# Mamba block with group norm, causal attention and an expert mixture

A Trainium2 kernel in raw Bass, and a series of changes to it. Each change is traced through the code, then its result is given.

A first block loads the weights by DMA and builds masks, selection matrices and constant columns in SBUF. In a second block each of the five engines runs its own `Fori` loop over the `B` batches: the tensor engine does the matmuls and transposes into the eight banks of `ps`, the vector engine scans, reduces and normalises, the scalar engine copies and applies activations, gpsimd forms the `read` products and the reciprocal roots, and the sync engine moves data. Order between engines comes from `Signal` objects, each holding one semaphore and a stride `per`, the amount added to it in a batch. A wait names a batch and a count, and `at` turns them into `batch * per + count`. Inside the loops, waits with count 0 refer to earlier batches and guard the reuse of buffers such as `xs` and `x_out`.

## The inputs

The reference program's inputs, by name, type and shape:

~~~text
x: float32 [8, 64, 32, 32]
L0_conv_W_in: float32 [64, 256]
L0_conv_conv_w: float32 [128, 2]
L0_conv_conv_b: float32 [128]
L0_conv_W_x: float32 [128, 36]
L0_conv_W_dt: float32 [4, 128]
L0_conv_b_dt: float32 [128]
L0_conv_A_log: float32 [128, 16]
L0_conv_D: float32 [128]
L0_conv_W_out: float32 [128, 64]
L0_conv_gn_gamma: float32 [64]
L0_conv_gn_beta: float32 [64]
L1_attn_w_attn: float32 [64, 192]
L1_attn_w_proj: float32 [64, 64]
L1_ffn_router_w: float32 [64, 8]
L1_ffn_router_b: float32 [8]
L1_ffn_expert_w: float32 [8, 64, 64]
L1_ffn_expert_b: float32 [8, 64]
~~~

## The kernel

This version passes the check below. Parts that the changes do not touch are left out, as marked.

~~~python
from contextlib import ExitStack
import concourse.bass as bass
from concourse import mybir
F32 = mybir.dt.float32
BF16 = mybir.dt.bfloat16
ALU = mybir.AluOpType
ACT = mybir.ActivationFunctionType
AX = mybir.AxisListType
P = 128
BANK = 512
MASKED = -1e30
GN_EPS = 1e-5
LN_EPS = 1e-5
class Signal:
    def __init__(self, ctx, nc, name, per):
        self.sem = ctx.enter_context(nc.semaphore(name))
        self.per = per
    def at(self, batch, count):
        return batch * self.per + count
def mamba_attention_moe(nc, x, W_in, conv_w, conv_b, W_x, W_dt, b_dt, A_log, D, W_out, gn_gamma, gn_beta,
                        w_attn, w_proj, router_w, router_b, expert_w, expert_b, out):
    B, C, HH, WW = x.shape
    T = HH * WW
    DI = W_in.shape[1] // 2
    R = W_dt.shape[0]
    NS = (W_x.shape[1] - R) // 2
    E = router_w.shape[1]
    H = 8
    DH = C // H
    G = 4
    CG = C // G
    TB = T // P
    NH = T // BANK
    QB = BANK // P
    CH = P // NS
    NJ = DI // CH
    NG = 4
    JG = NJ // NG
    GW = P // NG
    SCALE = float(DH) ** -0.5
    K1 = C + 32
    KQ = 9 * DH + 3
    QUAD = 4
# ... lines 44 to 46 left out
    qk_parts_dram = nc.dram_tensor("qk_parts_dram", (3, P, T), BF16, kind="Internal").ap()
    max_parts_dram = nc.dram_tensor("max_parts_dram", (3 * H, T), BF16, kind="Internal").ap()
    with ExitStack() as ctx:
        def sb(name, shape, dt=F32):
            return ctx.enter_context(nc.sbuf_tensor(name, shape, dt))
        ps = ctx.enter_context(nc.psum_tensor("ps", [P, 8, BANK], F32))
        def banks(n, k=1):
            return ps[:, n:n + k, :].rearrange("p a b -> p (a b)")
        w_conv = sb("w_conv", [P, DI])
        w_z = sb("w_z", [P, DI])
# ... lines 57 to 79 left out
        pick = sb("pick", [96, JG, NS, CH], BF16)
        fold = sb("fold", [P, JG, GW])
        state_sum = sb("state_sum", [P, CH])
        minus_half = sb("minus_half", [P, TB])
# ... lines 84 to 116 left out
        xn_t = sb("xn_t", [K1, T])
        v_aug = sb("v_aug", [P, TB, H, GW])
        q_stack = sb("q_stack", [P, H, T], BF16)
        k_stack = sb("k_stack", [P, H, T], BF16)
# ... lines 121 to 134 left out
        weights_in = ctx.enter_context(nc.semaphore("weights_in"))
        masks_built = ctx.enter_context(nc.semaphore("masks_built"))
        dve_setup = ctx.enter_context(nc.semaphore("dve_setup"))
        pe_setup = ctx.enter_context(nc.semaphore("pe_setup"))
        act_setup = ctx.enter_context(nc.semaphore("act_setup"))
        pool_chain = ctx.enter_context(nc.semaphore("pool_chain"))
        LOADS = 20 + NS
        setup_dmas = [0]
        with nc.Block() as block:
            @block.sync
            def _(sp):
                sp.wait_ge(dve_setup, 5)
                def load(dst, src, strided=False):
                    sp.dma_start(dst, src, allow_slow_non_contiguous=strided).then_inc(weights_in, 16)
                    setup_dmas[0] += 1
                load(w_conv[0:C, :], W_in[:, 0:DI])
                load(w_conv[C:2 * C, :], W_in[:, 0:DI])
                load(w_z[0:C, :], W_in[:, DI:2 * DI])
                load(conv_rows[:, :], conv_w.rearrange("(a d) k -> a (d k)", a=1).to_broadcast([P, 2 * DI]))
                load(conv_bias[:, :], conv_b.rearrange("(d a) -> d a", a=1))
                load(w_x[:, :], W_x[:, :])
                load(w_x_dt_t[:, :], W_x[:, 0:R].rearrange("d r -> r d"), strided=True)
                load(w_dt[:, :], W_dt[:, :])
                load(dt_bias[:, :], b_dt.rearrange("(d a) -> d a", a=1))
                for n in range(NS):
                    load(a_scale[n * CH:(n + 1) * CH, :], A_log[:, n].rearrange("(j e) -> e j", e=CH), strided=True)
                load(d_skip[:, :], D.rearrange("(d a) -> d a", a=1))
                load(w_out[:, :], W_out[:, :])
                load(gn_gamma_half[:, :], gn_gamma.rearrange("(d a) -> d a", a=1))
                load(gn_beta_half[:, :], gn_beta.rearrange("(d a) -> d a", a=1))
                load(w_qk[0:C, :], w_attn[:, 0:2 * C])
                load(w_v[0:C, :], w_attn[:, 2 * C:3 * C])
                load(w_o[:, :], w_proj[:, :])
                load(w_router[0:C, :], router_w[:, :])
                load(w_router[C:C + 1, :], router_b.rearrange("(a e) -> a e", a=1))
                load(w_expert[0:C, :, :], expert_w.rearrange("e d c -> d e c"))
                load(w_expert[C:C + 1, :, :], expert_b.rearrange("(a e) c -> a e c", a=1))
                assert setup_dmas[0] == LOADS
            @block.vector
            def _(dve):
                dve.memset(w_z[C:P, :], 0.0).then_inc(dve_setup, 1)
                dve.memset(w_qk[C:K1, :], 0.0).then_inc(dve_setup, 1)
                dve.memset(w_v[C:K1, :], 0.0).then_inc(dve_setup, 1)
                dve.memset(w_router[C:K1, :], 0.0).then_inc(dve_setup, 1)
                dve.memset(w_expert[C:K1, :, :], 0.0).then_inc(dve_setup, 1)
                dve.memset(xn_t[C:K1, :], 1.0).then_inc(dve_setup, 1)
                dve.memset(xs[C:2 * C, 0:1], 0.0).then_inc(dve_setup, 1)
                dve.memset(v_aug[:, :, :, DH:GW], 1.0).then_inc(dve_setup, 1)
                dve.memset(k_stack[64:96, :, :], 1.0).then_inc(dve_setup, 1)
                dve.memset(minus_half[:, :], -0.5).then_inc(dve_setup, 1)
                dve.memset(expert_start[:, :, :], 1.0).then_inc(dve_setup, 1)
                dve.wait_ge(dve_setup, 11)
                dve.memset(expert_start[:, :, 0:1], 0.0).then_inc(dve_setup, 1)
                dve.wait_ge(weights_in, 16 * LOADS)
                conv_k = conv_rows[:, :].rearrange("p (d k) -> p k d", k=2)
                for rows, tap in ((slice(0, C), 1), (slice(C, 2 * C), 0)):
                    dve.scalar_tensor_tensor(w_conv[rows, :], w_conv[rows, :], 0.5, conv_k[rows, tap, :],
                                             ALU.mult, ALU.mult).then_inc(dve_setup, 1)
                for t in (w_z[0:C, :], conv_bias[:, :], gn_gamma_half[:, :], gn_beta_half[:, :]):
                    dve.tensor_scalar(t, t, 0.5, None, ALU.mult).then_inc(dve_setup, 1)
                for k in range(2):
                    cols = w_x[:, R + k * NS:R + (k + 1) * NS]
                    dve.tensor_copy(w_bc[:, k, :, :], cols.unsqueeze(2).to_broadcast([P, NS, CH]))\
                       .then_inc(dve_setup, 1)
                dve.wait_ge(pe_setup, 1)
                dve.tensor_copy(w_dt_full[:, :], ps[:, 0, 0:DI]).then_inc(dve_setup, 1)
                dve.wait_ge(act_setup, 1)
                dve.tensor_scalar(a_scale[:, :], a_scale[:, :], -1.0, None, ALU.mult).then_inc(dve_setup, 1)
                dve.wait_ge(masks_built, 1)
                for q in range(JG):
                    dve.tensor_copy(fold[:, q, q * CH:(q + 1) * CH], state_sum[:, :]).then_inc(dve_setup, 1)
            @block.scalar
            def _(act):
                act.wait_ge(weights_in, 16 * LOADS)
                act.activation(a_scale[:, :], a_scale[:, :], ACT.Exp).then_inc(act_setup, 1)
            @block.tensor
            def _(pe):
                pe.wait_ge(weights_in, 16 * LOADS)
                pe.matmul(ps[:, 0, 0:DI], w_x_dt_t[:, :], w_dt[:, :], start=True, stop=True).then_inc(pe_setup, 1)
            @block.gpsimd
            def _(pool):
                step = [0]
                def then(ins):
                    ins.then_inc(pool_chain, 1)
                    step[0] += 1
                    pool.wait_ge(pool_chain, step[0])
                def diagonal(tile, pattern, base, fill=1.0, op=ALU.not_equal, mult=1):
                    then(pool.affine_select(out=tile, in_=tile, pattern=pattern, compare_op=op, fill=fill,
                                            base=base, channel_multiplier=mult))
                then(pool.memset(state_sum[:, :], 0.0))
                then(pool.memset(fold[:, :, :], 0.0))
                for n in range(NS):
                    diagonal(state_sum[:, :], [[-1, CH]], -CH * n)
                pool.memset(ident[:, :], 0.0).then_inc(masks_built, 1)
                then(pool.memset(ident_bf[:, :], 0.0))
                pool.wait_ge(masks_built, 1)
                diagonal(ident[:, :], [[-1, P]], 0)
                diagonal(ident_bf[:, :], [[-1, P]], 0)
                then(pool.memset(pick[:, :, :, :], 0.0))
                for part_row in range(3):
                    diagonal(pick[:, :, :, :], [[-CH, JG], [0, NS], [-1, CH]], -32 * part_row)
                then(pool.memset(mask_q[:, :], 0.0))
                diagonal(mask_q[:, :], [[-1, P]], 0, MASKED, ALU.is_ge)
                then(pool.memset(mask_k[:, :], 0.0))
                diagonal(mask_k[:, :], [[1, P]], 0, MASKED, ALU.is_ge, -1)
                then(pool.memset(group_mean[:, :, :], 1.0 / CG))
                diagonal(group_mean[:, :, :], [[-CG, G], [0, CG]], 0, 0.0, ALU.is_ge)
                diagonal(group_mean[:, :, :], [[CG, G], [0, CG]], CG - 1, 0.0, ALU.is_ge, -1)
        def signal(name, per):
            return Signal(ctx, nc, name, per)
        x_in = signal("x_in", 32)
        dt_rows_in = signal("dt_rows_in", 16 * 3 * NG)
        u_rows_in = signal("u_rows_in", 16 * 3 * NG)
        qk_parts_out = signal("qk_parts_out", 16 * 3)
        stacks_in = signal("stacks_in", 16 * 18)
        max_t_out = signal("max_t_out", 16)
        max_in = signal("max_in", 16)
        out_stored = signal("out_stored", 16)
        conv_ps = signal("conv_ps", 1)
        z_ps = signal("z_ps", 1)
        dt_ps = signal("dt_ps", 1)
        bc_ps = signal("bc_ps", 2)
        dt_rep = signal("dt_rep", NJ)
        u_rep = signal("u_rep", NJ)
        folded = signal("folded", JG)
        out_ps = signal("out_ps", 1)
        gn_ps = signal("gn_ps", 1)
        t1_ps = signal("t1_ps", 1)
        xnt_ps = signal("xnt_ps", 2)
        qk_ps = signal("qk_ps", 1)
        v_ps = signal("v_ps", 1)
        SCORE_STEPS = [(i, h, 4 if i < QB else 2) for i in range(TB) for h in range(0, H, 4 if i < QB else 2)]
        scores_ps = signal("scores_ps", len(SCORE_STEPS))
        max_t_ps = signal("max_t_ps", 1)
        GROUPS = [(quad, half) for quad in range(H // QUAD) for half in range(NH)]
        KEY_STEPS = [(n, quad, half, j) for n, (quad, half) in enumerate(GROUPS) for j in range(QB * (half + 1))]
        LAST_STEP = [max(s for s, ks in enumerate(KEY_STEPS) if ks[0] == n) for n in range(len(GROUPS))]
# ... lines 272 to 278 left out
        x_out_ps = signal("x_out_ps", 1)
        silu_parts = signal("silu_parts", 2)
        z_tanh_done = signal("z_tanh_done", 1)
        softplus_steps = signal("softplus_steps", 3)
        b_copied = signal("b_copied", 1)
        c_copied = signal("c_copied", 1)
        high_parts = signal("high_parts", 3)
        mid_parts = signal("mid_parts", 3)
        decayed = signal("decayed", NJ)
        gn_parts = signal("gn_parts", 2)
        t1_copied = signal("t1_copied", 1)
        squared = signal("squared", 2)
        xnt_copied = signal("xnt_copied", 2)
        exped = signal("exped", 2 * len(KEY_STEPS))
        acc_copied = signal("acc_copied", len(GROUPS))
        attn_t_copied = signal("attn_t_copied", 1)
        gate_exped = signal("gate_exped", 1)
        x_out_copied = signal("x_out_copied", 1)
        xc_ready = signal("xc_ready", 1)
        z_ready = signal("z_ready", 1)
        relued = signal("relued", 1)
        dt_ready = signal("dt_ready", 1)
        u_ready = signal("u_ready", 1)
        rests = signal("rests", 3)
        low_parts = signal("low_parts", 3)
        driven = signal("driven", NJ)
        scanned = signal("scanned", NJ)
        skipped = signal("skipped", 1)
        y_ready = signal("y_ready", 1)
        gn_chain = signal("gn_chain", 9)
        gn_bias = signal("gn_bias", 1)
        gn_gated = signal("gn_gated", 1)
        x1_ready = signal("x1_ready", 1)
        ln_chain = signal("ln_chain", 6)
        centred = signal("centred", 2)
        ln_var = signal("ln_var", 2)
        xn_ready = signal("xn_ready", 2)
        v_copied = signal("v_copied", 1)
        row_maxed = signal("row_maxed", len(SCORE_STEPS))
        max_chain = signal("max_chain", 3)
        max_parts_ready = signal("max_parts_ready", 1)
        max_t_copied = signal("max_t_copied", 1)
        den_ready = signal("den_ready", len(GROUPS))
        attn_ready = signal("attn_ready", len(GROUPS))
        t2_ready = signal("t2_ready", 1)
        gate_chain = signal("gate_chain", 15)
        gate_centred = signal("gate_centred", 1)
        weighted = signal("weighted", TB)
        combined = signal("combined", TB)
        x2_ready = signal("x2_ready", 1)
        read_out = signal("read_out", NJ)
        gn_rstd = signal("gn_rstd", 1)
        ln_rstd = signal("ln_rstd", 2)
        def chunk(k):
            g, q = k % NG, k // NG
            return g, q, JG * g + q
        def halves(n):
            return slice(n * BANK, (n + 1) * BANK)
        def tokens(i):
            return slice(i * P, (i + 1) * P)
        def dt_bank(k):
            return 0 if k % 2 == 0 else 4
        held = {}
        for name in ("pe", "dve"):
            held[name] = ctx.enter_context(nc.semaphore(f"held_{name}"))
        def hold(engine, name):
            engine.sem_inc(held[name])
        with nc.Block() as block:
            @block.sync
            def _(sp):
                with sp.Fori(0, B) as b:
                    sp.wait_ge(x1_ready.sem, x1_ready.at(b, 0))
                    sp.dma_start(xs[0:C, :], xr[b, :, :]).then_inc(x_in.sem, 16)
                    sp.dma_start(xs[C:2 * C, 1:T], xr[b, :, 0:T - 1]).then_inc(x_in.sem, 16)
                    for rows, arrived, first, n in ((dt_rows, dt_rows_in, 0, 0), (u_rows, u_rows_in, 3, 1)):
                        for p, parts in enumerate((high_parts, mid_parts, low_parts)):
                            sp.wait_ge(parts.sem, parts.at(b, n + 1))
                            for g in range(NG):
                                sp.dma_start(rows[32 * p:32 * (p + 1), g, :], part[first + p][GW * g:GW * (g + 1), :])\
                                  .then_inc(arrived.sem, 16)
                    for p, parts in enumerate((high_parts, mid_parts, low_parts)):
                        sp.wait_ge(parts.sem, parts.at(b, 3))
                        sp.dma_start(qk_parts_dram[p, :, :], part[p][:, :]).then_inc(qk_parts_out.sem, 16)
                    sp.wait_ge(qk_parts_out.sem, qk_parts_out.at(b, 48))
                    for p in range(3):
                        for r in range(3):
                            rows = slice(DH * (3 * p + r), DH * (3 * p + r + 1))
                            sp.dma_start(q_stack[rows, :, :],
                                         qk_parts_dram[p, 0:C, :].rearrange("(h d) t -> d h t", d=DH))\
                              .then_inc(stacks_in.sem, 16)
                            sp.dma_start(k_stack[rows, :, :],
                                         qk_parts_dram[r, C:2 * C, :].rearrange("(h d) t -> d h t", d=DH))\
                              .then_inc(stacks_in.sem, 16)
                    sp.wait_ge(max_t_copied.sem, max_t_copied.at(b, 1))
                    sp.dma_start(max_parts_dram[:, :], max_t[:, :]).then_inc(max_t_out.sem, 16)
                    sp.wait_ge(max_t_out.sem, max_t_out.at(b, 16))
                    sp.dma_start(q_stack[KQ - 3:KQ, :, :],
                                 max_parts_dram.rearrange("(r h) t -> r h t", h=H)).then_inc(max_in.sem, 16)
                    sp.wait_ge(x_out_copied.sem, x_out_copied.at(b, 1))
                    sp.dma_start(outr[b, :, :], x_out).then_inc(out_stored.sem, 16)
                sp.wait_ge(out_stored.sem, out_stored.at(B, 0))
            @block.gpsimd
            def _(pool):
                with pool.Fori(0, B) as b:
                    pool.wait_ge(c_copied.sem, c_copied.at(b, 1))
                    for k in range(NJ):
                        pool.wait_ge(scanned.sem, scanned.at(b, k + 1))
                        if k >= 2 * NG:
                            pool.wait_ge(folded.sem, folded.at(b, k // NG - 1))
                        pool.tensor_tensor(read[:, k % (2 * NG), :], state[:, k % 2, :], c_rep[:, :], ALU.mult)\
                            .then_inc(read_out.sem, 1)
                    pool.wait_ge(gn_chain.sem, gn_chain.at(b, 7))
                    pool.tensor_tensor(gn_v[:, 1:2], gn_v[:, 0:1], minus_half[0:C, 0:1], ALU.pow)\
                        .then_inc(gn_rstd.sem, 1)
                    for n in range(2):
                        pool.wait_ge(ln_var.sem, ln_var.at(b, n + 1))
                        pool.tensor_tensor(ln_s[:, 4, :], ln_s[:, 3, :], minus_half[:, :], ALU.pow)\
                            .then_inc(ln_rstd.sem, 1)
            @block.scalar
            def _(act):
                with act.Fori(0, B) as b:
# ... lines 400 to 414 left out
                    act.copy(c_rep[:, :], banks(2, 2)).then_inc(c_copied.sem, 1)
                    act.wait_ge(qk_parts_out.sem, qk_parts_out.at(b, 0))
                    for n, (src, ready) in enumerate(((dt, dt_ready), (u, u_ready))):
                        act.wait_ge(ready.sem, ready.at(b, 1))
# ... lines 419 to 436 left out
                    def norm(n):
                        act.wait_ge(centred.sem, centred.at(b, n + 1))
                        act.activation(xsq[:, :, :], xcen[:, :, :], ACT.Square).then_inc(squared.sem, 1)
                        if n == 0:
                            act.copy(t1[:, :, :], banks(3).rearrange("p (i c) -> p i c", c=C))\
                               .then_inc(t1_copied.sem, 1)
                        act.wait_ge(xnt_ps.sem, xnt_ps.at(b, n + 1))
                        act.copy(xn_t[0:C, :], banks(4 - n, 2)[0:C, :]).then_inc(xnt_copied.sem, 1)
# ... lines 445 to 450 left out
                    def copy_sums(n):
                        act.wait_ge(values_added.sem, values_added.at(b, LAST_STEP[n] + 1))
                        if n >= 2:
                            act.wait_ge(heads_t_ps.sem, heads_t_ps.at(b, n - 1))
                        act.copy(acc_sb[:, n % 2, :], banks(6 + n % 2)).then_inc(acc_copied.sem, 1)
# ... lines 456 to 472 left out
                    act.wait_ge(x_out_ps.sem, x_out_ps.at(b, 1))
                    act.wait_ge(out_stored.sem, out_stored.at(b, 0))
                    act.copy(x_out, banks(0, 2)[0:C, :]).then_inc(x_out_copied.sem, 1)
            @block.vector
            def _(dve):
                with dve.Fori(0, B) as b:
# ... lines 479 to 499 left out
                    def make_drive(k):
                        dve.wait_ge(u_rep.sem, u_rep.at(b, k + 1))
                        if k >= 3:
                            dve.wait_ge(scanned.sem, scanned.at(b, k - 2))
                        dve.tensor_tensor(drive[:, k % 3, :], banks(2, 2), b_rep[:, :], ALU.mult)\
                           .then_inc(driven.sem, 1)
# ... lines 506 to 508 left out
                        if k + 1 < NJ:
                            make_drive(k + 1)
                        dve.wait_ge(decayed.sem, decayed.at(b, k + 1))
                        dve.wait_ge(driven.sem, driven.at(b, k + 1))
                        if k >= 2:
                            dve.wait_ge(read_out.sem, read_out.at(b, k - 1))
                        dve.tensor_tensor_scan(state[:, k % 2, :], decay[:, k % 2, :], drive[:, k % 3, :], 0.0,
                                               ALU.mult, ALU.add).then_inc(scanned.sem, 1)
                    dve.wait_ge(folded.sem, folded.at(b, JG))
                    dve.scalar_tensor_tensor(y_skip, xc[:, :], d_skip[:, :], banks(6, 2), ALU.mult, ALU.add)\
                       .then_inc(skipped.sem, 1)
                    dve.wait_ge(skipped.sem, skipped.at(b, 1))
                    dve.tensor_tensor(y, y_skip, z_gate[:, :], ALU.mult).then_inc(y_ready.sem, 1)
                    dve.wait_ge(out_ps.sem, out_ps.at(b, 1))
                    for h in range(NH):
                        dve.bn_stats(gn_stats[:, h, :], ps[0:C, h, :]).then_inc(gn_chain.sem, 1)
                    dve.wait_ge(gn_chain.sem, gn_chain.at(b, 2))
                    hold(dve, "dve")
                    dve.bn_aggr(gn_mv[:, :], gn_stats[:, :, :]).then_inc(gn_chain.sem, 1)
                    dve.wait_ge(gn_chain.sem, gn_chain.at(b, 3))
                    dve.scalar_tensor_tensor(gn_mv[:, 1:2], gn_mv[:, 0:1], gn_mv[:, 0:1], gn_mv[:, 1:2],
                                             ALU.mult, ALU.add).then_inc(gn_chain.sem, 1)
                    dve.wait_ge(gn_ps.sem, gn_ps.at(b, 1))
                    dve.tensor_copy(gn_group[:, :], ps[0:C, 2, 0:2]).then_inc(gn_chain.sem, 1)
                    dve.wait_ge(gn_chain.sem, gn_chain.at(b, 5))
                    mean, mean_sq = gn_group[:, 0:1], gn_group[:, 1:2]
                    dve.scalar_tensor_tensor(gn_v[:, 3:4], mean, mean, mean_sq, ALU.mult, ALU.subtract)\
                       .then_inc(gn_chain.sem, 1)
                    dve.wait_ge(gn_chain.sem, gn_chain.at(b, 6))
                    dve.tensor_scalar(gn_v[:, 0:1], gn_v[:, 3:4], -1.0, GN_EPS, ALU.mult, ALU.add)\
                       .then_inc(gn_chain.sem, 1)
                    dve.wait_ge(gn_rstd.sem, gn_rstd.at(b, 1))
                    dve.tensor_tensor(gn_v[:, 2:3], gn_v[:, 1:2], gn_gamma_half[:, :], ALU.mult)\
                       .then_inc(gn_chain.sem, 1)
                    dve.wait_ge(gn_chain.sem, gn_chain.at(b, 8))
# ... lines 544 to 549 left out
                    dve.wait_ge(gn_gated.sem, gn_gated.at(b, 1))
                    dve.tensor_tensor(x1[:, :], x1[:, :], xs[0:C, :], ALU.add).then_inc(x1_ready.sem, 1)
                    def norm(n, src):
                        dve.tensor_reduce(ln_s[:, 0, :], src, AX.X, ALU.add).then_inc(ln_chain.sem, 1)
# ... lines 554 to 572 left out
                    dve.wait_ge(v_ps.sem, v_ps.at(b, 1))
                    dve.tensor_copy(v_aug[:, :, :, 0:DH], banks(2).rearrange("p (i h d) -> p i h d", h=H, d=DH))\
                       .then_inc(v_copied.sem, 1)
                    dve.wait_ge(mid_parts.sem, mid_parts.at(b, 3))
# ... lines 577 to 584 left out
                    dve.wait_ge(row_maxed.sem, row_maxed.at(b, len(SCORE_STEPS)))
                    dve.tensor_copy(max_parts[:, :, 0, :], row_max[:, :, :]).then_inc(max_chain.sem, 1)
                    dve.wait_ge(max_chain.sem, max_chain.at(b, 1))
                    dve.tensor_tensor(max_rest[:, 0, :, :], row_max[:, :, :], max_parts[:, :, 0, :], ALU.subtract)\
                       .then_inc(max_chain.sem, 1)
                    dve.wait_ge(max_chain.sem, max_chain.at(b, 2))
                    dve.tensor_copy(max_parts[:, :, 1, :], max_rest[:, 0, :, :]).then_inc(max_chain.sem, 1)
                    dve.wait_ge(max_chain.sem, max_chain.at(b, 3))
                    dve.tensor_tensor(max_parts[:, :, 2, :], max_rest[:, 0, :, :], max_parts[:, :, 1, :],
                                      ALU.subtract).then_inc(max_parts_ready.sem, 1)
                    dve.wait_ge(max_t_ps.sem, max_t_ps.at(b, 1))
                    dve.tensor_copy(max_t[:, :], banks(0).bitcast(BF16)[0:3 * H, :]).then_inc(max_t_copied.sem, 1)
                    for n, (quad, half) in enumerate(GROUPS):
                        dve.wait_ge(heads_t_ps.sem, heads_t_ps.at(b, n + 1))
                        heads = banks(4 + n % 2).rearrange("p (i h d) -> p i h d", i=QB, d=GW)
                        blocks, hs = slice(half * QB, (half + 1) * QB), slice(quad * QUAD, (quad + 1) * QUAD)
                        dve.reciprocal(den[:, blocks, hs], heads[:, :, :, DH]).then_inc(den_ready.sem, 1)
                        dve.wait_ge(den_ready.sem, den_ready.at(b, n + 1))
                        out_heads = attn[:, blocks, :].rearrange("p i (h d) -> p i h d", d=DH)[:, :, hs, :]
                        dve.tensor_tensor(out_heads, heads[:, :, :, 0:DH],
                                          den[:, blocks, hs].unsqueeze(3).to_broadcast([P, QB, QUAD, DH]),
                                          ALU.mult).then_inc(attn_ready.sem, 1)
                    dve.wait_ge(proj_ps.sem, proj_ps.at(b, 1))
# ... lines 608 to 616 left out
                    def then(ins):
                        step[0] += 1
                        ins.then_inc(gate_chain.sem, 1)
                        dve.wait_ge(gate_chain.sem, gate_chain.at(b, step[0]))
                    def flat(t):
                        return t.rearrange("p i e -> p (i e)")
                    def per_expert(t):
                        return t.unsqueeze(2).to_broadcast([P, TB, E])
                    dve.wait_ge(router_ps.sem, router_ps.at(b, 1))
                    logits = banks(5)[:, 0:TB * E].rearrange("p (i e) -> p i e", e=E)
# ... lines 627 to 659 left out
            def _(pe):
                with pe.Fori(0, B) as b:
                    pe.wait_ge(x_in.sem, x_in.at(b, 32))
                    pe.wait_ge(x_out_copied.sem, x_out_copied.at(b, 0))
                    for h in range(NH):
                        last = pe.matmul(ps[:, h, :], w_conv[:, :], xs[:, halves(h)], start=True, stop=True)
# ... lines 666 to 680 left out
                    def replicate(k, bank, rows):
                        g, q, _ = chunk(k)
                        for h in range(NH):
                            last = pe.matmul(ps[:, bank + h, :], pick[:, q, :, :].rearrange("p n e -> p (n e)"),
                                             rows[:, g, halves(h)], start=True, stop=True)
                        return last
                    def fold_round(q):
                        pe.wait_ge(read_out.sem, read_out.at(b, NG * (q + 1)))
                        for h in range(NH):
                            for g in range(NG):
                                k = NG * q + g
                                last = pe.matmul(ps[GW * g:GW * (g + 1), 6 + h, :], fold[:, q, :],
                                                 read[:, k % (2 * NG), halves(h)], start=(q == 0), stop=(q == JG - 1))
                        last.then_inc(folded.sem, 1)
# ... lines 695 to 700 left out
                        else:
                            pe.wait_ge(decayed.sem, decayed.at(b, k - 1))
                        replicate(k, dt_bank(k), dt_rows).then_inc(dt_rep.sem, 1)
                        if k == 0:
                            pe.wait_ge(u_rows_in.sem, u_rows_in.at(b, 16 * 3 * NG))
                            pe.wait_ge(c_copied.sem, c_copied.at(b, 1))
                        else:
                            pe.wait_ge(driven.sem, driven.at(b, k))
                        replicate(k, 2, u_rows).then_inc(u_rep.sem, 1)
                        if k >= NG + 1 and k % NG == 1:
                            fold_round(k // NG - 1)
                    fold_round(JG - 1)
                    pe.wait_ge(y_ready.sem, y_ready.at(b, 1))
                    for h in range(NH):
                        last = pe.matmul(ps[0:C, h, :], w_out[:, :], y[:, halves(h)], start=True, stop=True)
                    last.then_inc(out_ps.sem, 1)
                    pe.wait_ge(gn_chain.sem, gn_chain.at(b, 4))
                    hold(pe, "pe")
                    pe.matmul(ps[0:C, 2, 0:2], group_mean[:, :, :].rearrange("p g c -> p (g c)"), gn_mv[:, :],
                              start=True, stop=True).then_inc(gn_ps.sem, 1)
                    def to_tokens(src, dst):
                        for i in range(TB):
                            last = pe.transpose(dst[:, i * C:(i + 1) * C], src[:, tokens(i)], ident[0:C, 0:C])
                        return last
                    def to_channels(src, dst):
                        for i in range(TB):
                            last = pe.transpose(dst[0:C, tokens(i)], src[:, i, :], ident[:, :])
                        return last
                    pe.wait_ge(x1_ready.sem, x1_ready.at(b, 1))
                    hold(pe, "pe")
                    to_tokens(x1, banks(3)).then_inc(t1_ps.sem, 1)
                    pe.wait_ge(xn_ready.sem, xn_ready.at(b, 1))
                    hold(pe, "pe")
                    to_channels(xn, banks(4, 2)).then_inc(xnt_ps.sem, 1)
                    pe.wait_ge(xnt_copied.sem, xnt_copied.at(b, 1))
                    for h in range(NH):
                        last = pe.matmul(ps[:, h, :], w_qk[:, :], xn_t[:, halves(h)], start=True, stop=True)
                    last.then_inc(qk_ps.sem, 1)
                    for i in range(TB):
                        last = pe.matmul(ps[:, 2, i * C:(i + 1) * C], xn_t[:, tokens(i)], w_v[:, :],
                                         start=True, stop=True)
                    last.then_inc(v_ps.sem, 1)
                    pe.wait_ge(stacks_in.sem, stacks_in.at(b, 16 * 18))
                    pe.wait_ge(v_copied.sem, v_copied.at(b, 1))
                    for s, (i, h0, nh) in enumerate(SCORE_STEPS):
                        if s >= 2:
                            pe.wait_ge(row_maxed.sem, row_maxed.at(b, s - 1))
                        per_head = BANK // BANK if nh == 4 else 2
                        for hh in range(nh):
                            bank = 4 * (s % 2) + hh * per_head
                            for h in range(i // QB + 1):
                                diagonal = h == i // QB
                                w = P * (i % QB + 1) if diagonal else BANK
                                last = pe.matmul(ps[:, bank + h, 0:w], q_stack[0:9 * DH, h0 + hh, tokens(i)],
                                                 k_stack[0:9 * DH, h0 + hh, h * BANK:h * BANK + w],
                                                 start=True, stop=not diagonal)
                                if diagonal:
# ... lines 758 to 765 left out
                    def add_values(s):
                        n, quad, half, j = KEY_STEPS[s]
                        lo = max(0, j * P - half * BANK)
                        pe.wait_ge(exped.sem, exped.at(b, 2 * s + 2))
                        if n >= 2 and j == 0:
                            pe.wait_ge(acc_copied.sem, acc_copied.at(b, n - 1))
                        for hq in range(QUAD):
                            last = pe.matmul(ps[GW * hq:GW * (hq + 1), 6 + n % 2, lo:BANK],
                                             v_aug[:, j, quad * QUAD + hq, :],
                                             probs[:, (2 * s + hq // 2) % 4, hq % 2, 0:BANK - lo],
                                             start=(j == 0), stop=(j == QB * (half + 1) - 1))
                        last.then_inc(values_added.sem, 1)
                    def heads_to_tokens(n):
                        pe.wait_ge(acc_copied.sem, acc_copied.at(b, n + 1))
                        if n >= 2:
                            pe.wait_ge(attn_ready.sem, attn_ready.at(b, n - 1))
                        for i in range(QB):
                            last = pe.transpose(ps[:, 4 + n % 2, tokens(i)], acc_sb[:, n % 2, tokens(i)], ident[:, :])
                        last.then_inc(heads_t_ps.sem, 1)
# ... lines 785 to 792 left out
                            for hh in range(2):
                                head = quad * QUAD + 2 * pair + hh
                                bank = 2 * (m % 2) + hh
                                diagonal = lo == j * P
                                last = pe.matmul(ps[:, bank, 0:w], k_stack[0:KQ, head, tokens(j)],
                                                 q_stack[0:KQ, head, lo:lo + w], start=True, stop=not diagonal)
                                if diagonal:
                                    last = pe.matmul(ps[:, bank, 0:P], ident_bf[:, :], mask_k[:, :],
                                                     start=False, stop=True)
                            last.then_inc(weights_ps.sem, 1)
                        if s > 0:
                            add_values(s - 1)
                        if n > 0 and s == LAST_STEP[n - 1] + 3:
                            heads_to_tokens(n - 1)
                    add_values(len(KEY_STEPS) - 1)
                    heads_to_tokens(len(GROUPS) - 1)
                    pe.wait_ge(attn_ready.sem, attn_ready.at(b, len(GROUPS)))
                    hold(pe, "pe")
                    to_channels(attn, banks(0, 2)).then_inc(attn_t_ps.sem, 1)
                    pe.wait_ge(attn_t_copied.sem, attn_t_copied.at(b, 1))
                    for i in range(TB):
                        last = pe.matmul(ps[:, 2, i * C:(i + 1) * C], attn_t[:, tokens(i)], w_o[:, :],
                                         start=True, stop=True)
                    last.then_inc(proj_ps.sem, 1)
                    pe.wait_ge(xn_ready.sem, xn_ready.at(b, 2))
                    hold(pe, "pe")
                    to_channels(xn, banks(3, 2)).then_inc(xnt_ps.sem, 1)
                    pe.wait_ge(xnt_copied.sem, xnt_copied.at(b, 2))
                    for i in range(TB):
                        last = pe.matmul(ps[:, 5, i * E:(i + 1) * E], xn_t[:, tokens(i)], w_router[:, :],
                                         start=True, stop=True)
                    last.then_inc(router_ps.sem, 1)
                    for i in range(TB):
                        if i >= 2:
                            pe.wait_ge(weighted.sem, weighted.at(b, i - 1))
                        pe.matmul(ps[:, 6 + i % 2, :], xn_t[:, tokens(i)], w_expert[:, :, :].rearrange("p e c -> p (e c)"),
                                  start=True, stop=True).then_inc(expert_ps.sem, 1)
                    pe.wait_ge(x2_ready.sem, x2_ready.at(b, 1))
                    hold(pe, "pe")
                    to_channels(moe_out, banks(0, 2)).then_inc(x_out_ps.sem, 1)
_INS = ["x", "L0_conv_W_in", "L0_conv_conv_w", "L0_conv_conv_b", "L0_conv_W_x", "L0_conv_W_dt", "L0_conv_b_dt",
        "L0_conv_A_log", "L0_conv_D", "L0_conv_W_out", "L0_conv_gn_gamma", "L0_conv_gn_beta", "L1_attn_w_attn",
        "L1_attn_w_proj", "L1_ffn_router_w", "L1_ffn_router_b", "L1_ffn_expert_w", "L1_ffn_expert_b"]
def kernel(**inputs):
# ... lines 837 to 841 left out
    for name in _INS:
        a = np.ascontiguousarray(inputs[name])
        arrays[f"in_{name}"] = a
        args.append(nc.dram_tensor(f"in_{name}", a.shape, mybir.dt.from_np(a.dtype), kind="ExternalInput").ap())
    out = nc.dram_tensor("out", inputs["x"].shape, F32, kind="ExternalOutput").ap()
    mamba_attention_moe(nc, *args, out)
    r = run_bass_kernel_spmd(nc, [arrays], core_ids=[0])
    return r.results[0]["out"]
~~~

## The check

Each version is built for the chip and then run in the instruction-level simulator with its race detector on. The run must end, and the outputs must be finite and agree with the reference within bounds. A version can fail by a data race (a PSUM bank conflict among them), a semaphore race, a deadlock, NaN or inf, wrong values, a read of memory that it has not written, or a refusal by the build. The simulator fills memory that was never written with NaN and refuses most reads of bytes that still belong to an earlier tile.

## Change 1, to the kernel above

~~~diff
--- before.py
+++ after.py
@@ -12,11 +12,12 @@
 GN_EPS = 1e-5
 LN_EPS = 1e-5
 class Signal:
-    def __init__(self, ctx, nc, name, per):
+    def __init__(self, ctx, nc, name, per, base=0):
         self.sem = ctx.enter_context(nc.semaphore(name))
         self.per = per
+        self.base = base
     def at(self, batch, count):
-        return batch * self.per + count
+        return batch * self.per + (self.base + count)
 def mamba_attention_moe(nc, x, W_in, conv_w, conv_b, W_x, W_dt, b_dt, A_log, D, W_out, gn_gamma, gn_beta,
                         w_attn, w_proj, router_w, router_b, expert_w, expert_b, out):
     B, C, HH, WW = x.shape
@@ -240,16 +241,16 @@
                 then(pool.memset(group_mean[:, :, :], 1.0 / CG))
                 diagonal(group_mean[:, :, :], [[-CG, G], [0, CG]], 0, 0.0, ALU.is_ge)
                 diagonal(group_mean[:, :, :], [[CG, G], [0, CG]], CG - 1, 0.0, ALU.is_ge, -1)
-        def signal(name, per):
-            return Signal(ctx, nc, name, per)
+        def signal(name, per, base=0):
+            return Signal(ctx, nc, name, per, base)
         x_in = signal("x_in", 32)
         dt_rows_in = signal("dt_rows_in", 16 * 3 * NG)
         u_rows_in = signal("u_rows_in", 16 * 3 * NG)
-        qk_parts_out = signal("qk_parts_out", 16 * 3)
+        qk_parts_out = signal("qk_parts_out", 16 * 3, base=1)
         stacks_in = signal("stacks_in", 16 * 18)
         max_t_out = signal("max_t_out", 16)
         max_in = signal("max_in", 16)
-        out_stored = signal("out_stored", 16)
+        out_stored = signal("out_stored", 16, base=1)
         conv_ps = signal("conv_ps", 1)
         z_ps = signal("z_ps", 1)
         dt_ps = signal("dt_ps", 1)
@@ -293,7 +294,7 @@
         acc_copied = signal("acc_copied", len(GROUPS))
         attn_t_copied = signal("attn_t_copied", 1)
         gate_exped = signal("gate_exped", 1)
-        x_out_copied = signal("x_out_copied", 1)
+        x_out_copied = signal("x_out_copied", 1, base=1)
         xc_ready = signal("xc_ready", 1)
         z_ready = signal("z_ready", 1)
         relued = signal("relued", 1)
@@ -308,7 +309,7 @@
         gn_chain = signal("gn_chain", 9)
         gn_bias = signal("gn_bias", 1)
         gn_gated = signal("gn_gated", 1)
-        x1_ready = signal("x1_ready", 1)
+        x1_ready = signal("x1_ready", 1, base=1)
         ln_chain = signal("ln_chain", 6)
         centred = signal("centred", 2)
         ln_var = signal("ln_var", 2)
@@ -379,6 +380,8 @@
                 sp.wait_ge(out_stored.sem, out_stored.at(B, 0))
             @block.gpsimd
             def _(pool):
+                for across_batches in (out_stored, x1_ready, x_out_copied, qk_parts_out):
+                    pool.sem_inc(across_batches.sem, across_batches.base)
                 with pool.Fori(0, B) as b:
                     pool.wait_ge(c_copied.sem, c_copied.at(b, 1))
                     for k in range(NJ):
~~~

The change adds a `base` offset to `Signal`, sets it to 1 for four signals, and has the gpsimd engine add that base to their semaphores before its loop. Two things are to be checked: whether each wait on `qk_parts_out` and `out_stored` still needs every DMA increment it stands for, and whether the first waits on `x1_ready` and `x_out_copied` are met by the gpsimd increments alone.

The sync engine issues three DMAs of 16 on `qk_parts_out` per batch. With base 1, `qk_parts_out.at(b, 48)` is 48b + 49, and by that wait 3(b + 1) DMAs have been issued, so the most the semaphore can hold is 1 + 48(b + 1) = 48b + 49. Every increment is needed. The scalar engine's `at(b, 0)` is 48b + 1, the gpsimd 1 plus all earlier batches, and for b > 0 batch b's DMAs are issued only after the sync engine has passed that same value; batch 0 has no earlier DMA to wait for. For `out_stored`, `at(b, 0)` is 16b + 1, and store b is issued only after the copy of `x_out` behind that wait, so all b earlier stores are needed. The final `at(B, 0)` is 16B + 1, which needs all B.

The sync engine's `x1_ready.at(0, 0)` and the tensor engine's `x_out_copied.at(0, 0)` are both 1. The `pool.sem_inc` lines stand ahead of `pool.Fori`; gpsimd's earlier `wait_ge` calls are on `pool_chain` and `masks_built`, which it raises itself. Both first waits are met by it alone. Later thresholds, b + 1 and b + 2, are the old ones plus that 1.

Verdict: it passes the check.

Result: the version passed the check.

## Change 2, to the kernel above

~~~diff
--- before.py
+++ after.py
@@ -523,7 +523,6 @@
                     for h in range(NH):
                         dve.bn_stats(gn_stats[:, h, :], ps[0:C, h, :]).then_inc(gn_chain.sem, 1)
                     dve.wait_ge(gn_chain.sem, gn_chain.at(b, 2))
-                    hold(dve, "dve")
                     dve.bn_aggr(gn_mv[:, :], gn_stats[:, :, :]).then_inc(gn_chain.sem, 1)
                     dve.wait_ge(gn_chain.sem, gn_chain.at(b, 3))
                     dve.scalar_tensor_tensor(gn_mv[:, 1:2], gn_mv[:, 0:1], gn_mv[:, 0:1], gn_mv[:, 1:2],
@@ -715,7 +714,6 @@
                         last = pe.matmul(ps[0:C, h, :], w_out[:, :], y[:, halves(h)], start=True, stop=True)
                     last.then_inc(out_ps.sem, 1)
                     pe.wait_ge(gn_chain.sem, gn_chain.at(b, 4))
-                    hold(pe, "pe")
                     pe.matmul(ps[0:C, 2, 0:2], group_mean[:, :, :].rearrange("p g c -> p (g c)"), gn_mv[:, :],
                               start=True, stop=True).then_inc(gn_ps.sem, 1)
                     def to_tokens(src, dst):
~~~

The change removes the `hold` call before `bn_aggr` on the vector engine and the one before the `group_mean` matmul on the tensor engine. Two things are to be checked: whether the wait on `gn_chain.at(b, 2)` alone orders both `bn_stats` writes of `gn_stats` before `bn_aggr`, and whether the wait on `gn_chain.at(b, 4)` alone orders the final `gn_mv` before the matmul reads it.

`act.copy(xn_t[0:C, :], banks(4 - n, 2)[0:C, :])` fills `T` columns from two banks of 512, so `T` is 1024 and `NH` is 2. The two `bn_stats` each add 1 to `gn_chain`, whose stride is 9, and `gn_chain.at(b, 2)` is 9b + 2. `bn_aggr`, the third increment, stands behind that wait, so only both `bn_stats` can complete the count. The Trainium skill's Vector page says that the pipeline drain does not make a same-engine read after write safe and that a semaphore does; this wait is that semaphore. The removed `hold` only ran `engine.sem_inc(held[name])`, which waits for nothing.

`bn_aggr` is increment 3, and the `scalar_tensor_tensor` that rewrites `gn_mv[:, 1:2]` is increment 4. The fifth, the copy into `gn_group`, waits for `gn_ps.at(b, 1)`, which the `group_mean` matmul itself raises. Hence 9b + 4 is reached only when the last write of `gn_mv` has completed, and the tensor engine's wait sits directly ahead of the matmul that reads it.

Verdict: it passes the check.

Result: the version passed the check.

## Change 3, on top of change 1

~~~diff
--- before.py
+++ after.py
@@ -294,7 +294,7 @@
         acc_copied = signal("acc_copied", len(GROUPS))
         attn_t_copied = signal("attn_t_copied", 1)
         gate_exped = signal("gate_exped", 1)
-        x_out_copied = signal("x_out_copied", 1, base=1)
+        x_out_copied = signal("x_out_copied", 1)
         xc_ready = signal("xc_ready", 1)
         z_ready = signal("z_ready", 1)
         relued = signal("relued", 1)
@@ -380,8 +380,6 @@
                 sp.wait_ge(out_stored.sem, out_stored.at(B, 0))
             @block.gpsimd
             def _(pool):
-                for across_batches in (out_stored, x1_ready, x_out_copied, qk_parts_out):
-                    pool.sem_inc(across_batches.sem, across_batches.base)
                 with pool.Fori(0, B) as b:
                     pool.wait_ge(c_copied.sem, c_copied.at(b, 1))
                     for k in range(NJ):
~~~

The change returns `x_out_copied` to base 0 and removes the gpsimd loop that added the bases, leaving `base=1` on `out_stored`, `x1_ready` and `qk_parts_out`. Two things are to be checked: whether the thresholds of `x_out_copied` match the increments that the scalar engine makes, and whether the first waits on `x1_ready`, `qk_parts_out` and `out_stored` can be met by increments that remain.

The scalar engine's `act.copy(x_out, banks(0, 2)[0:C, :])` adds 1 to `x_out_copied` per batch. With base 0, the tensor engine's `at(b, 0)` asks for b and the sync engine's `at(b, 1)` for b + 1, which matches those increments. In batch 0 the tensor engine's wait asks for 0 and would pass, but it comes after `pe.wait_ge(x_in.sem, x_in.at(b, 32))`.

`x1_ready` still has base 1, so the sync engine's opening wait, `x1_ready.at(0, 0)`, asks for 1 while the semaphore is 0. The increment that remains is on the vector engine's add of `xs[0:C, :]` into `x1`, behind its wait for `out_ps.at(b, 1)`. `out_ps` is raised by the tensor engine, which first needs `x_in` at 32. The two DMAs that add 16 each to `x_in` follow the `x1_ready` wait on the sync queue. Sync waits for vector, vector for tensor, and tensor for sync, so the loads of batch 0 are never issued.

`qk_parts_out.at(0, 0)` and `out_stored.at(0, 0)` also ask for 1, and their DMAs sit behind the same blocked wait.

Verdict: it deadlocks.

Result: the version deadlocked.

~~~text
DeadlockException: Deadlock detected!
simulate(): machine quiescent with 10 timeline(s) still parked — deadlock:
  Core 0: SP waits for DVE, DVE waits for ACT, ACT waits for PE, PE waits for SP.
  The program has branches, so an instruction said to be still to come may never run.
  Core 0: SP is stuck at I-2501 (FusedRegOps, just before kernel.py:352): x1_ready (Sem168) is 0 and must be >= 1. DVE I-1153 (TensorTensor, kernel.py:552) would add 1, but comes 112 instructions after I-938, where DVE is stuck.
  Core 0: DVE is stuck at I-938 (TensorScalarPtr, kernel.py:481): silu_parts (Sem137) is 0 and must be >= 2. ACT I-475 (Activation, kernel.py:402) would add 1, but ACT is stuck at it; 1 more instruction would add to it.
[cut]
~~~
